# A change to a kernel

A Trainium2 kernel in raw Bass. Each change is traced through the code before it is run; then its result is given, and at the end why.

## The inputs

From the reference program:

~~~python
kernel_name = 'mk_flamingo_gated_d1_seqx_r4_15d10f'
~~~

The reference program's inputs, by name, type and shape:

~~~text
x: float32 [8, 100, 1024]
ctx_4096: float32 [8, 361, 1024]
g_xattn: float32 [1]
g_ffn: float32 [1]
L0_xattn_Wq: float32 [1024, 4096]
L0_xattn_Wk: float32 [1024, 1024]
L0_xattn_Wv: float32 [1024, 1024]
L0_xattn_Wo: float32 [4096, 1024]
L0_xattn_q_norm_w: float32 [128]
L0_xattn_k_norm_w: float32 [128]
L0_ffn_router_w: float32 [8, 1024]
L0_ffn_router_b: float32 [8]
L0_ffn_A: float32 [8, 16, 1024]
L0_ffn_Bm: float32 [8, 1024, 16]
~~~

## The kernel

This version passes the check below. Parts that the changes do not touch are left out, as marked.

~~~python
from contextlib import ExitStack
import numpy as np
import concourse.bass as bass
from concourse import mybir
F32 = mybir.dt.float32
F32R = mybir.dt.float32r
U32 = mybir.dt.uint32
ACT = mybir.ActivationFunctionType
ALU = mybir.AluOpType
AX = mybir.AxisListType
P = 128
B = 8
NQ = 100
NC = 361
NK = NC + NQ
NKE = NK + NK % 2
D = 1024
C = D // P
HD = 128
H = 32
G = 8
R = H // G
# ... lines 23 to 29 stand in the diff
TH = 2
TB = B // TH
TW = TB * NQ
E = 8
ER = 128
AE = ER + E
# ... lines 36 to 38 left out
def build(nc, x, ctxT, Wq, Wkv, Wo, AR, BmT, vecs, rows, out):
    with ExitStack() as ctx:
        def sem(name):
            return ctx.enter_context(nc.semaphore(name))
        def sb(stack, name, shape, dt=F32):
            return stack.enter_context(nc.sbuf_tensor(name, shape, dt))
        xnT_d = nc.dram_tensor("xnT_d", [B, P, C, NQ], F32).ap()
        q_d = nc.dram_tensor("q_d", [G, P, B, QW], F32).ap()
        at_d = nc.dram_tensor("at_d", [STAGES, GH, P, QW], F32).ap()
        ident = sb(ctx, "ident", [P, P])
# ... lines 49 to 66 left out
        mx = sb(ctx, "mx", [P, R])
        nm = sb(ctx, "nm", [P, R])
        rqs = sb(ctx, "rqs", [P, R])
        nrq = sb(ctx, "nrq", [P, R])
        rs = sb(ctx, "rs", [P, R])
        rr = sb(ctx, "rr", [P, R])
        with ExitStack() as a1:
            xa = sb(a1, "xa", [P, B, D])
            xT_raw = sb(a1, "xT_raw", [P, B, C, NQ])
# ... lines 76 to 84 stand in the diff
            wq_raw = sb(a2, "wq_raw", [P, 2, C, HD])
            wq_hi = sb(a2, "wq_hi", [P, 2, C, HD], F32R)
            wq_lo = sb(a2, "wq_lo", [P, 2, C, HD], F32R)
            qo = sb(a2, "qo", [P, B, R, NQ])
            sq = sb(a2, "sq", [P, TH, TW])
        with ExitStack() as b2:
            k_raw = sb(b2, "k_raw", [P, 2, KT, KW])
            v_raw = sb(b2, "v_raw", [P, 2, KT, KW])
            ksq = sb(b2, "ksq", [P, KW])
            w_raw = sb(b2, "w_raw", [P, 2, 2 * KW])
            q_raw = sb(b2, "q_raw", [P, QW])
            q_hi = sb(b2, "q_hi", [P, QW], F32R)
            q_lo = sb(b2, "q_lo", [P, QW], F32R)
            k_n = sb(b2, "k_n", [P, KT, HD])
# ... lines 99 to 102 left out
            pr = sb(b2, "pr", [P, 2, R, NK])
# ... lines 104 to 129 left out
        bst.close()
        c1 = ctx.enter_context(ExitStack())
        wo_raw = sb(c1, "wo_raw", [P, 2, R, 512])
        at_raw = sb(c1, "at_raw", [P, 2, TB, QW])
        wo_hi = sb(c1, "wo_hi", [P, 2, R, 512], F32R)
        wo_lo = sb(c1, "wo_lo", [P, 2, R, 512], F32R)
        at_hi = sb(c1, "at_hi", [P, 2, TB, QW], F32R)
# ... lines 137 to 142 stand in the diff
        tanh_done = sem("tanh_done")
        cffn_done = sem("cffn_done")
        x_in = [sem(f"x_in{b}") for b in range(B)]
# ... lines 146 to 151 left out
        xt_raw_done = sem("xt_raw_done")
        xt_hi_done = sem("xt_hi_done")
        xt_lo_done = sem("xt_lo_done")
        xnT_stored = sem("xnT_stored")
# ... lines 156 to 164 left out
        rqt_done = sem("rqt_done")
        rq_done = sem("rq_done")
        pad_done = sem("pad_done")
# ... lines 168 to 174 stand in the diff
        v_proj_done = sem("v_proj_done")
        k_raw_done = sem("k_raw_done")
        ksq_done = sem("ksq_done")
        v_raw_done = sem("v_raw_done")
# ... lines 179 to 193 left out
        mx_done = sem("mx_done")
        nm_done = sem("nm_done")
        exp_done = sem("exp_done")
# ... lines 197 to 203 left out
        ao_stored = [sem("ao_stored0"), sem("ao_stored1")]
# ... lines 205 to 237 left out
        def later(n, k):
            return not isinstance(n, int) or n >= k
        def stages(eng, stage):
            stage(0, 0, 0)
            with eng.Fori(1, 6, 2) as s:
                stage(s, 1, 0)
                stage(s + 1, 0, 0)
            stage(7, 1, 0)
            with eng.Fori(8, 13, 2) as s:
                stage(s, 0, 1)
                stage(s + 1, 1, 1)
            stage(14, 0, 1)
            stage(15, 1, 1)
        def projects(s):
            return not isinstance(s, int) or s + 1 < STAGES
# ... lines 253 to 260 stand in the diff
            sp.dma_start(rowc[:], rows).then_inc(consts_in, 16)
            for b in range(B):
                sp.dma_start(xa[0:NQ, b, :], x[b]).then_inc(x_in[b], 16)
                if b < 2:
                    sp.dma_start(wq_raw[:, b], Wq[b]).then_inc(wq_in[b], 16)
            for b in range(B):
                sp.wait_ge(xt_raw_done, b + 1)
                sp.dma_start(xnT_d[b], xT_raw[:, b]).then_inc(xnT_stored, 16)
            def queries(g):
                for i in range(R):
                    h = 4 * g + i
                    if isinstance(h, int) and h < H - 2 or not isinstance(h, int):
                        sp.wait_ge(wq_lo_done, h + 1)
                        sp.dma_start(wq_raw[:, i % 2], Wq[h + 2] if isinstance(h, int) else
                                     Wq[bass.ds(h + 2, 1)].rearrange("o p c n -> p (o c) n")).then_inc(wq_in[i % 2], 16)
                    if isinstance(g, int) and g == 0:
                        for c in (2 * i, 2 * i + 1):
                            if c >= 2:
                                sp.wait_ge(w_lo_done, c - 1)
                            sp.dma_start(wstage(c), Wkv[0, :, c]).then_inc(w_in[c % 2], 16)
                sp.wait_ge(qo_done, 8 * g + 8)
                if isinstance(g, int):
                    sp.dma_start(q_d[g], qo[:].rearrange("p b i q -> p b (i q)")).then_inc(qo_stored, 16)
                else:
# ... lines 285 to 308 stand in the diff
                    sp.wait_ge(q_lo_done, u)
                else:
                    sp.wait_ge(qo_stored, 16 * G)
                if isinstance(s, int):
                    src = q_d[half * GH + j, :, s % B]
                else:
                    src = q_d[half * GH + j, :, bass.ds(s - B * half, 1)].rearrange("p o q -> p (o q)")
                sp.dma_start(q_raw[:], src).then_inc(q_in, 16)
            def store_attn(s, j):
                u = 4 * s + j
                sp.wait_ge(ao_done, u + 1)
# ... lines 320 to 344 stand in the diff
                if later(m, 2):
                    sp.wait_ge(wo_lo_done, 2 * m - 2)
                if isinstance(gp, int):
                    g = 2 * gp + k
                    wsrc = Wo[nh, g]
                    asrc = at_g[g // GH, TB * th:TB * th + TB, g % GH].rearrange("b p q -> p b q")
                else:
                    wsrc = Wo[nh, bass.ds(2 * gp + k, 1)].rearrange("o p i n -> p (o i) n")
                    asrc = at_g[bass.ds(gp // 2, 1), TB * th:TB * th + TB, bass.ds(gp % 2 * 2 + k, 1)]\
                        .rearrange("h b o p q -> p (h b o) q")
                sp.dma_start(wo_raw[:, k], wsrc).then_inc(wo_in[k], 16)
                sp.dma_start(at_raw[:, k], asrc).then_inc(wo_in[k], 16)
            def combo(th, nh, first=0):
                if not first:
                    chunk(th, nh, 0, 0)
                    chunk(th, nh, 0, 1)
# ... lines 361 to 371 stand in the diff
                sp.dma_start(xr[0:NQ, t % 2], x[t]).then_inc(xr_in[t % 2], 16)
            def store(t):
                sp.wait_ge(x2_done, 2 * t + 2)
                sp.dma_start(out[t], x2[0:NQ, t % 2]).then_inc(x2_stored[t % 2], 16)
            sp.wait_ge(ao_stored[0], 16 * 2 * STAGES)
            sp.wait_ge(ao_stored[1], 16 * 2 * STAGES)
# ... lines 378 to 397 left out
        def _(pool):
            pool.memset(ident[:], 0.0).then_inc(pool_consts, 1)
# ... lines 400 to 439 left out
        def _(pe):
            def three(o, lh, ll, rh, rl, start, stop):
                pe.matmul(o, lh, rh, start=start, stop=False)
                pe.matmul(o, lh, rl, start=False, stop=False)
                return pe.matmul(o, ll, rh, start=False, stop=stop)
            pe.wait_ge(pool_consts, 5)
            for b in range(B):
                pe.wait_ge(xn_done, b + 1)
                if b >= 2:
                    pe.wait_ge(xt_raw_done, b - 1)
                for c in range(C):
                    bank = ps[4 + 2 * (b % 2) + c // 4]
                    mm = pe.transpose(bank[:, (c % 4) * NQ:(c % 4 + 1) * NQ], xa[0:NQ, b, c * P:(c + 1) * P],
                                      ident[0:NQ, 0:NQ])
                mm.then_inc(xt_done, 1)
            def squares(h, th, i):
# ... lines 456 to 458 left out
                for b in range(TB):
                    mm = pe.matmul(ps[4 + i % 2][0:NQ, TB * th + b:TB * th + b + 1],
                                   sq[:, th, b * NQ:(b + 1) * NQ], ones[:], start=True, stop=True)
                mm.then_inc(ss_done, 1)
            def queries(g):
                for i in range(R):
                    h = 4 * g + i
                    pe.wait_ge(wq_lo_done, h + 1)
                    for th in range(TH):
                        if isinstance(g, int) and g == 0 and i == 0:
                            pe.wait_ge(xt_lo_done, TB * (th + 1))
# ... lines 470 to 472 left out
                        for c in range(C):
                            mm = three(o, wq_hi[:, i % 2, c], wq_lo[:, i % 2, c],
                                       xT_hi[:, c, th * TW:(th + 1) * TW], xT_lo[:, c, th * TW:(th + 1) * TW],
                                       c == 0, c == C - 1)
                        mm.then_inc(q_done, 1)
# ... lines 478 to 485 left out
            def proj_chunk(s, j, half, n):
                v = 4 * s + 4 + j
                isv, cc = n // 4, 2 * (n % 4)
                if n == 0:
                    pe.wait_ge(kv_lo_done, v + 1)
                    if later(v, 1):
                        pe.wait_ge(ksq_done, v)
                if n == 4 and later(v, 1):
                    pe.wait_ge(v_raw_done, v)
# ... lines 495 to 501 stand in the diff
                    mm.then_inc(k_proj_done, 1)
                if n == 7:
                    mm.then_inc(v_proj_done, 1)
            def turn_keys(u):
                pe.wait_ge(kn_done, u + 1)
                if later(u, 1):
# ... lines 508 to 523 stand in the diff
                    pe.wait_ge(p_done, 4 * u + 4)
                a = 4 * u + t
                if later(a, 2):
# ... lines 527 to 533 stand in the diff
                if t == 0:
                    pe.wait_ge(v_lo_done, u + 1)
                    if later(u, 1):
                        pe.wait_ge(ao_done, u)
                r = ROWS[t]
                mm = three(ps[BPV][:, 0:QW], v_hi[0:r, t], v_lo[0:r, t], pT_hi[0:r, t], pT_lo[0:r, t],
                           t == 0, t == KT - 1)
                if t == KT - 1:
                    mm.then_inc(pv_done, 1)
            def slot(s, j, half, attend, project):
                u = 4 * s + j
                prev = attend and later(u, 1)
                par = (j + 1) % 2
                nhalf = 1 if isinstance(s, int) and s == B - 1 else half
# ... lines 548 to 571 stand in the diff
                c_(4)
                if attend:
                    scores(u, 2)
                if prev:
                    values(u - 1, 2)
                c_(5)
                if attend:
                    scores(u, 3)
# ... lines 580 to 588 left out
            last = 4 * STAGES - 1
# ... lines 590 to 594 left out
            def chunk(th, nh, gp, k, first=False, last=False):
                m = 16 * th + 8 * nh + 2 * gp + k
                pe.wait_ge(wo_lo_done, 2 * m + 2)
                for i in range(R):
                    for n in range(4):
                        mm = three(ps[n][:, 0:TW].rearrange("p (b q) -> p b q", b=TB),
                                   wo_hi[:, k, i, n * P:(n + 1) * P], wo_lo[:, k, i, n * P:(n + 1) * P],
                                   at_hi[:, k, :, i * NQ:(i + 1) * NQ], at_lo[:, k, :, i * NQ:(i + 1) * NQ],
                                   first and i == 0, last and i == R - 1)
                return mm
            def combo(th, nh):
# ... lines 606 to 609 left out
                for k in range(2):
                    chunk(th, nh, 0, k, first=k == 0).then_inc(wo_used, 1)
                with pe.Fori(1, G // 2 - 1) as gp:
                    for k in range(2):
                        chunk(th, nh, gp, k).then_inc(wo_used, 1)
                for k in range(2):
                    chunk(th, nh, G // 2 - 1, k, last=k == 1).then_inc(wo_used, 1)
            def turn_out(t):
# ... lines 618 to 623 left out
                for c in range(C):
                    mm = pe.transpose(ps[4 + c // 4][0:NQ, (c % 4) * P:(c % 4 + 1) * P],
                                      oT[:, c, (t % TB) * NQ:(t % TB + 1) * NQ], ident[:])
                mm.then_inc(t1_done, 1)
            def turn_y(t):
# ... lines 629 to 631 left out
                for c in range(C):
                    mm = pe.transpose(ps[6 + c // 4][:, (c % 4) * NQ:(c % 4 + 1) * NQ],
                                      y[0:NQ, t % 2, c * P:(c + 1) * P], ident[0:NQ, 0:NQ])
                mm.then_inc(t2_done, 1)
            def low_rank(t):
# ... lines 637 to 641 left out
                for c in range(C):
                    mm = pe.matmul(ps[0][0:NQ, 0:AE], yT[:, t % 2, c], ar[:, c], start=(c == 0), stop=(c == C - 1))
                mm.then_inc(ae_done, 1)
            def turn_h(t):
# ... lines 646 to 648 left out
                pe.transpose(ps[1][:, 0:NQ], hw[0:NQ], ident[0:NQ, 0:NQ]).then_inc(t3_done, 1)
# ... lines 650 to 669 left out
            pe.wait_ge(x2_done, 2 * TB)
# ... lines 671 to 674 left out
        def _(act):
            act.wait_ge(consts_in, 32)
            act.activation(gates_t[:], rowc[:, 0:2], ACT.Tanh).then_inc(tanh_done, 1)
            def wq_split(g, i):
# ... lines 679 to 682 left out
                act.activation(wq_hi[:, k], wq_raw[:, k], ACT.Copy).then_inc(wq_hi_done, 1)
            wq_split(0, 0)
            wq_split(0, 1)
            for b in range(B):
                act.wait_ge(xt_done, b + 1)
                for n in range(2):
# ... lines 689 to 694 stand in the diff
                    if c == 0:
                        act.wait_ge(xt_lo_done, B)
                        act.wait_ge(xnT_stored, 16 * B)
                elif c == 0:
                    act.wait_ge(v_proj_done, 4 * B)
                act.activation(w_hi[:, c], wstage(c) if half == 0 else w_raw[:, c % 2], ACT.Copy).then_inc(w_hi_done, 1)
            def queries(g):
                for i in range(R):
# ... lines 703 to 710 left out
                    if isinstance(g, int) and g == 0:
                        w_split(2 * i, 0)
                        w_split(2 * i + 1, 0)
            queries(0)
            with act.Fori(1, G - 1) as g:
                queries(g)
# ... lines 717 to 727 stand in the diff
            def q_split(u):
                act.wait_ge(q_in, 16 * (u + 1))
                if later(u, 1):
                    act.wait_ge(s_done, 4 * u)
                act.activation(q_hi[:], q_raw[:], ACT.Copy).then_inc(q_hi_done, 1)
            def slot(s, j, par, half, attend, project):
                u, v = 4 * s + j, 4 * s + 4 + j
                prev = attend and later(u, 1)
                def p_split(t):
                    act.wait_ge(pt_done, 4 * (u - 1) + t + 1)
                    act.activation(pT_hi[0:ROWS[t], t], ps[BPT[t % 2]][0:ROWS[t], 0:QW], ACT.Copy).then_inc(pT_hi_done, 1)
                def exps(i):
                    a = 4 * u + i
# ... lines 741 to 747 stand in the diff
                    act.activation(kT_hi[:], ps[BKT][:, 0:NKE], ACT.Copy).then_inc(kT_hi_done, 1)
# ... lines 749 to 765 stand in the diff
                        act.wait_ge(kn_done, 4 * s)
                    act.activation(k_raw[:, 1 - par, j], ps[BK][:, 0:KW], ACT.Copy).then_inc(k_raw_done, 1)
# ... lines 768 to 782 stand in the diff
                    act.wait_ge(v_raw_done, 4 * s + 4)
                    if prev:
                        act.wait_ge(pv_done, u)
                    act.activation(v_hi[:], v_raw[:, par, :, j * HD:(j + 1) * HD], ACT.Copy).then_inc(v_hi_done, 1)
                    if j + 1 < GH or projects(s):
                        q_split(u + 1)
                if project:
                    act.wait_ge(v_proj_done, v + 1)
                    if j == 0 and later(s, 1):
                        act.wait_ge(v_lo_done, 4 * s)
                    act.activation(v_raw[:, 1 - par, j], ps[BV][:, 0:KW], ACT.Copy).then_inc(v_raw_done, 1)
# ... lines 794 to 797 left out
            last = 4 * STAGES - 1
            for t in range(KT):
                act.wait_ge(pt_done, 4 * last + t + 1)
                act.activation(pT_hi[0:ROWS[t], t], ps[BPT[t % 2]][0:ROWS[t], 0:QW], ACT.Copy).then_inc(pT_hi_done, 1)
            act.wait_ge(pv_done, last + 1)
            act.wait_ge(ao_stored[1], 16 * (2 * STAGES - 1))
            act.activation(ao[:, 1], ps[BPV][:, 0:QW], ACT.Copy).then_inc(ao_done, 1)
            def chunk(th, nh, gp, k):
                m = 16 * th + 8 * nh + 2 * gp + k
                act.wait_ge(wo_in[k], 32 * (8 * th + 4 * nh + gp + 1))
                if later(m, 2):
                    act.wait_ge(wo_used, m - 1)
                act.activation(wo_hi[:, k], wo_raw[:, k], ACT.Copy).then_inc(wo_hi_done, 1)
                act.activation(at_hi[:, k], at_raw[:, k], ACT.Copy).then_inc(wo_hi_done, 1)
# ... lines 812 to 817 left out
            def accumulators(th, nh):
                act.wait_ge(wo_used, 16 * th + 8 * nh + 8)
                for n in (2, 3):
                    act.activation(oT[:, 4 * nh + n], ps[n][:, 0:TW], ACT.Copy).then_inc(oT_act, 1)
            def turned_y(t):
# ... lines 823 to 825 left out
                for n in range(2):
                    act.activation(yT[:, t % 2, 4 * n:4 * n + 4].rearrange("p c q -> p (c q)"), ps[6 + n][:, 0:4 * NQ],
                                   ACT.Copy).then_inc(yT_done, 1)
            def exps2(t):
# ... lines 830 to 832 left out
                act.activation(ex[0:NQ], top[0:NQ, 0:2], ACT.Exp, bias=ntop[0:NQ]).then_inc(ex_done, 1)
            def turned_h(t):
# ... lines 835 to 837 left out
                act.activation(hwT[:], ps[1][:, 0:NQ], ACT.Copy).then_inc(hwT_done, 1)
# ... lines 839 to 857 left out
        def _(dve):
# ... lines 859 to 863 left out
            def wq_split(k, h):
                dve.wait_ge(wq_hi_done, h + 1)
                dve.tensor_tensor(wq_lo[:, k], wq_raw[:, k], wq_hi[:, k], ALU.subtract).then_inc(wq_lo_done, 1)
            def stats(b):
                dve.wait_ge(x_in[b], 16)
                for n in range(2):
# ... lines 870 to 880 stand in the diff
            stats(0)
            for b in range(B):
                if b + 1 < B:
# ... lines 884 to 886 left out
                dve.tensor_scalar(xa[0:NQ, b], xa[0:NQ, b], mv[0:NQ, b, 0:1], rstd[0:NQ, b, 1:2],
                                  ALU.subtract, ALU.mult).then_inc(xn_done, 1)
# ... lines 889 to 894 left out
            def w_split(c, half):
                dve.wait_ge(w_hi_done, C * half + c + 1)
                src = wstage(c) if half == 0 else w_raw[:, c % 2]
                dve.tensor_tensor(w_lo[:, c], src, w_hi[:, c], ALU.subtract).then_inc(w_lo_done, 1)
# ... lines 899 to 904 left out
            def keep_rms(h, i):
                dve.wait_ge(rqt_done, h + 1)
                dst = rq[0:NQ, h] if isinstance(h, int) else rq[0:NQ, bass.ds(h, 1)].rearrange("p o b -> p (o b)")
                dve.tensor_scalar(dst, rqt[0:NQ, i % R], 1.0, None, ALU.mult).then_inc(rq_done, 1)
# ... lines 909 to 931 left out
                queries(g)
            queries(G - 1)
            mean_squares(H - 1, R - 1)
# ... lines 935 to 942 stand in the diff
            def normalise_keys(s, j, par):
                u = 4 * s + j
                dve.wait_ge(rk_done, 4 * s + 4)
                dve.wait_ge(k_raw_done, 4 * s + 4)
                if later(u, 1):
                    dve.wait_ge(kt_done, u)
                dve.tensor_tensor(k_n[:], k_raw[:, par, :, j * HD:(j + 1) * HD],
                                  rk[:, par, :, j:j + 1].to_broadcast([P, KT, HD]), ALU.mult).then_inc(kn_done, 1)
            def q_split(u):
                dve.wait_ge(q_hi_done, u + 1)
                dve.tensor_tensor(q_lo[:], q_raw[:], q_hi[:], ALU.subtract).then_inc(q_lo_done, 1)
            def query_scales(s, j, half):
                u = 4 * s + j
                if later(u, 1):
                    dve.wait_ge(exp_done, 4 * u)
                elif isinstance(u, int):
                    dve.wait_ge(rq_done, H)
                h0 = R * (half * GH + j)
                if isinstance(s, int):
                    src = rq[0:NQ, h0:h0 + R, s % B]
                else:
                    src = rq[0:NQ, h0:h0 + R, bass.ds(s - B * half, 1)].rearrange("p h o -> p (h o)")
                dve.tensor_scalar(rqs[0:NQ], src, 1.0, None, ALU.mult).then_inc(rqs_done, 1)
                dve.tensor_scalar(nrq[0:NQ], src, -1.0, None, ALU.mult).then_inc(nrq_done, 1)
            def slot(s, j, par, half, attend, project):
                u, v, w = 4 * s + j, 4 * s + 4 + j, 4 * s + 7 + j
                prev = attend and later(u, 1)
                def p_split(t):
                    dve.wait_ge(pT_hi_done, 4 * (u - 1) + t + 1)
                    dve.tensor_tensor(pT_lo[0:ROWS[t], t], ps[BPT[t % 2]][0:ROWS[t], 0:QW], pT_hi[0:ROWS[t], t],
                                      ALU.subtract).then_inc(pT_lo_done, 1)
# ... lines 974 to 980 stand in the diff
                    dve.wait_ge(mx_done, a + 1)
                    dve.tensor_tensor(nm[0:NQ, i:i + 1], mx[0:NQ, i:i + 1], nrq[0:NQ, i:i + 1], ALU.mult).then_inc(nm_done, 1)
                def scale(i):
                    a = 4 * u + i
                    dve.wait_ge(exp_done, a + 1)
                    dve.reciprocal(rr[0:NQ, i:i + 1], rs[0:NQ, i:i + 1]).then_inc(rr_done, 1)
                    dve.wait_ge(rr_done, a + 1)
# ... lines 988 to 1023 stand in the diff
                    kv_split(w, (j + 3) % 4)
# ... lines 1025 to 1036 stand in the diff
            normalise_keys(0, 0, 0)
            stages(dve, lambda s, par, half: [slot(s, j, par, half, True, projects(s)) for j in range(GH)])
            last = 4 * STAGES - 1
            for t in range(KT):
                dve.wait_ge(pT_hi_done, 4 * last + t + 1)
                dve.tensor_tensor(pT_lo[0:ROWS[t], t], ps[BPT[t % 2]][0:ROWS[t], 0:QW], pT_hi[0:ROWS[t], t],
                                  ALU.subtract).then_inc(pT_lo_done, 1)
            def chunk(th, nh, gp, k):
                m = 16 * th + 8 * nh + 2 * gp + k
                dve.wait_ge(wo_hi_done, 2 * m + 1)
                dve.tensor_tensor(wo_lo[:, k], wo_raw[:, k], wo_hi[:, k], ALU.subtract).then_inc(wo_lo_done, 1)
                dve.wait_ge(wo_hi_done, 2 * m + 2)
                dve.tensor_tensor(at_lo[:, k], at_raw[:, k], at_hi[:, k], ALU.subtract).then_inc(wo_lo_done, 1)
# ... lines 1050 to 1069 left out
            def norm(t):
# ... lines 1071 to 1074 left out
                dve.tensor_scalar(y[0:NQ, t % 2], x1[0:NQ, t % 3], mv[0:NQ, t, 0:1], mv2[0:NQ, t, 1:2],
                                  ALU.subtract, ALU.mult).then_inc(y_done, 1)
            def route(t):
# ... lines 1078 to 1087 left out
                dve.tensor_reduce(exs[0:NQ], ex[0:NQ], AX.X, ALU.add).then_inc(gate_step, 1)
# ... lines 1089 to 1135 left out
            experts(TB)
def kernel(x, ctx_4096, g_xattn, g_ffn, L0_xattn_Wq, L0_xattn_Wk, L0_xattn_Wv, L0_xattn_Wo,
           L0_xattn_q_norm_w, L0_xattn_k_norm_w, L0_ffn_router_w, L0_ffn_router_b, L0_ffn_A, L0_ffn_Bm):
# ... lines 1139 to 1147 stand in the diff
        "Wo": a(L0_xattn_Wo).reshape(G, R, HD, 2, 512).transpose(3, 0, 2, 1, 4),
        "AR": np.concatenate([a(L0_ffn_A).reshape(ER, D), a(L0_ffn_router_w)], axis=0)
                .T.reshape(C, P, AE).transpose(1, 0, 2),
        "BmT": a(L0_ffn_Bm).transpose(0, 2, 1).reshape(ER, D),
        "vecs": np.stack([a(L0_xattn_q_norm_w), a(L0_xattn_k_norm_w)], axis=1),
        "rows": np.broadcast_to(np.concatenate([a(g_xattn), a(g_ffn), a(L0_ffn_router_b),
                                                np.arange(E, dtype=np.float32)]), (P, 2 + 2 * E)),
# ... lines 1155 to 1161 left out
~~~

## The check

Each version is built for the chip and then run in the instruction-level simulator with its race detector on. The run must end, and the outputs must be finite and agree with the reference within bounds. A version can fail by a data race, a semaphore race, a deadlock, NaN or inf, wrong values, a read of memory that it has not written, or a refusal by the build. The simulator fills memory that was never written with NaN and refuses most reads of bytes that still belong to an earlier tile.

## Change 1, to the kernel above

~~~diff
--- before.py
+++ after.py
@@ -23,7 +23,9 @@
 HALVES = 2
 GH = G // HALVES
 KT = 4
-ROWS = [P, P, P, NK - 3 * P]
+ROWS = [121, 120, 120, NQ]
+OFF = [0, 121, 241, NC]
+RMAX = max(ROWS)
 QW = R * NQ
 KW = GH * HD
 STAGES = HALVES * B
@@ -76,9 +78,9 @@
         bst = ExitStack()
         w_hi = sb(bst, "w_hi", [P, C, 2 * KW], F32R)
         w_lo = sb(bst, "w_lo", [P, C, 2 * KW], F32R)
-        kv_raw = sb(bst, "kv_raw", [P, C, NK])
-        kv_hi = sb(bst, "kv_hi", [P, C, KT * P], F32R)
-        kv_lo = sb(bst, "kv_lo", [P, C, KT * P], F32R)
+        kv_raw = sb(bst, "kv_raw", [P, KT, C * RMAX])
+        kv_hi = sb(bst, "kv_hi", [P, KT, C, P], F32R)
+        kv_lo = sb(bst, "kv_lo", [P, KT, C, P], F32R)
         with ExitStack() as a2:
             xT_hi = sb(a2, "xT_hi", [P, C, B * NQ], F32R)
             xT_lo = sb(a2, "xT_lo", [P, C, B * NQ], F32R)
@@ -137,6 +139,8 @@
         at_lo = sb(c1, "at_lo", [P, 2, TB, QW], F32R)
         ps = [ctx.enter_context(nc.psum_tensor(f"bank{i}", [P, 512], F32)) for i in range(8)]
         BK, BV, BS, BPT, BPV, BKT = 0, 1, (2, 3), (4, 5), 6, 7
+        def sbank(i, last):
+            return (BS + (BK, BV))[i] if last else BS[i % 2]
         consts_in = sem("consts_in")
         pool_consts = sem("pool_consts")
         wqk_done = sem("wqk_done")
@@ -168,7 +172,7 @@
         w_in = [sem("w_in0"), sem("w_in1")]
         w_hi_done = sem("w_hi_done")
         w_lo_done = sem("w_lo_done")
-        kv_in = sem("kv_in")
+        kv_in = [sem(f"kv_in{t}") for t in range(KT)]
         kv_hi_done = sem("kv_hi_done")
         kv_lo_done = sem("kv_lo_done")
         k_proj_done = sem("k_proj_done")
@@ -253,8 +257,10 @@
         def splits(s, j):
             return not isinstance(s, int) or 4 * s + j + 7 < 4 * STAGES
         def wstage(c):
-            flat = kv_raw[:].rearrange("p c k -> p (c k)")
+            flat = kv_raw[:].rearrange("p t k -> p (t k)")
             return flat[:, (c % 2) * 2 * KW:(c % 2 + 1) * 2 * KW]
+        def raw_tile(t):
+            return kv_raw[:, t, 0:C * ROWS[t]].rearrange("p (c k) -> p c k", c=C)
         @block.sync
         def _(sp):
             sp.dma_start(qkw[:], vecs).then_inc(consts_in, 16)
@@ -285,24 +291,25 @@
                     sp.dma_start(q_d[bass.ds(g, 1)].rearrange("o p b q -> p (o b) q"),
                                  qo[:].rearrange("p b i q -> p b (i q)")).then_inc(qo_stored, 16)
             queries(0)
-            def load_kv(n):
+            def load_kv(n, t):
                 if later(n, 1):
-                    sp.wait_ge(kv_lo_done, 4 * n)
+                    sp.wait_ge(kv_lo_done, 4 * (n - 1) + t + 1)
+                dst = kv_raw[:, t, 0:C * ROWS[t]]
+                if t < KT - 1:
+                    cols = slice(C * OFF[t], C * (OFF[t] + ROWS[t]))
+                    src = ctxT[n % B, :, cols] if isinstance(n, int) else \
+                        ctxT[bass.ds(n % B, 1), :, cols].rearrange("o p k -> p (o k)")
                 else:
-                    sp.wait_ge(w_lo_done, C)
-                    sp.wait_ge(xnT_stored, 16 * B)
-                if isinstance(n, int):
-                    src, lat = ctxT[n % B], xnT_d[n % B]
-                else:
-                    src = ctxT[bass.ds(n % B, 1)].rearrange("o p c k -> p (o c) k")
-                    lat = xnT_d[bass.ds(n % B, 1)].rearrange("o p c k -> p (o c) k")
-                sp.dma_start(kv_raw[:, :, 0:NC], src).then_inc(kv_in, 16)
-                sp.dma_start(kv_raw[:, :, NC:NK], lat).then_inc(kv_in, 16)
-            load_kv(0)
+                    src = xnT_d[n % B].rearrange("p c k -> p (c k)") if isinstance(n, int) else \
+                        xnT_d[bass.ds(n % B, 1)].rearrange("o p c k -> p (o c k)")
+                sp.dma_start(dst, src).then_inc(kv_in[t], 16)
+            sp.wait_ge(w_lo_done, C)
+            sp.wait_ge(xnT_stored, 16 * B)
+            for t in range(KT):
+                load_kv(0, t)
             with sp.Fori(1, G - 1) as g:
                 queries(g)
             queries(G - 1)
-            load_kv(1)
             def load_q(s, j, half):
                 u = 4 * s + j
                 if later(u, 1):
@@ -320,25 +327,8 @@
                 dst = at_d[s, j] if isinstance(s, int) else at_d[bass.ds(s, 1), j].rearrange("o p q -> p (o q)")
                 sp.dma_start(dst, ao[:, j % 2]).then_inc(ao_stored[j % 2], 16)
             load_q(0, 0, 0)
-            def stage(s, par, half):
-                for j in range(GH):
-                    if j == 0 and isinstance(s, int) and s == B - 1:
-                        for c in range(C):
-                            if c >= 2:
-                                sp.wait_ge(w_lo_done, C + c - 1)
-                            sp.dma_start(w_raw[:, c % 2], Wkv[1, :, c]).then_inc(w_in[c % 2], 16)
-                    if j == 0 and splits(s, 1):
-                        load_kv(s + 2)
-                    if j + 1 < GH:
-                        load_q(s, j + 1, half)
-                    elif projects(s):
-                        last_of_half = isinstance(s, int) and s == B - 1
-                        load_q(s + 1, 0, 1 if last_of_half else half)
-                    if j >= 1:
-                        store_attn(s, j - 1)
-                    elif later(s, 1):
-                        store_attn(s - 1, GH - 1)
-            stages(sp, stage)
+            for t in range(KT):
+                load_kv(1, t)
             at_g = at_d.rearrange("(h b) g p q -> h b g p q", h=HALVES)
             def chunk(th, nh, gp, k):
                 m = 16 * th + 8 * nh + 2 * gp + k
@@ -361,11 +351,31 @@
                 with sp.Fori(1, G // 2) as gp:
                     chunk(th, nh, gp, 0)
                     chunk(th, nh, gp, 1)
-            sp.wait_ge(v_proj_done, 4 * STAGES)
-            sp.wait_ge(ao_stored[0], 16 * 2 * (STAGES - 1))
-            sp.wait_ge(ao_stored[1], 16 * 2 * (STAGES - 1))
-            chunk(0, 0, 0, 0)
-            chunk(0, 0, 0, 1)
+            def stage(s, par, half):
+                for j in range(GH):
+                    if j == 0 and isinstance(s, int) and s == B - 1:
+                        for c in range(C):
+                            if c >= 2:
+                                sp.wait_ge(w_lo_done, C + c - 1)
+                            sp.dma_start(w_raw[:, c % 2], Wkv[1, :, c]).then_inc(w_in[c % 2], 16)
+                    if splits(s, 1):
+                        load_kv(s + 2, j)
+                    if isinstance(s, int) and s == STAGES - 1 and j == 0:
+                        sp.wait_ge(v_proj_done, 4 * STAGES)
+                        sp.wait_ge(ao_stored[0], 32 * (B + TB))
+                        sp.wait_ge(ao_stored[1], 32 * (B + TB))
+                        chunk(0, 0, 0, 0)
+                        chunk(0, 0, 0, 1)
+                    if j + 1 < GH:
+                        load_q(s, j + 1, half)
+                    elif projects(s):
+                        last_of_half = isinstance(s, int) and s == B - 1
+                        load_q(s + 1, 0, 1 if last_of_half else half)
+                    if j >= 1:
+                        store_attn(s, j - 1)
+                    elif later(s, 1):
+                        store_attn(s - 1, GH - 1)
+            stages(sp, stage)
             sp.wait_ge(ao_done, 4 * STAGES)
             sp.dma_start(at_d[STAGES - 1, GH - 1], ao[:, 1]).then_inc(ao_stored[1], 16)
             def load_x(t):
@@ -495,7 +505,7 @@
                 for c in (cc, cc + 1):
                     if j == 0 and isv == 0:
                         pe.wait_ge(w_lo_done, C * half + c + 1)
-                    mm = three(ps[BV if isv else BK][:, 0:KW], kv_hi[:, c, j * P:(j + 1) * P], kv_lo[:, c, j * P:(j + 1) * P],
+                    mm = three(ps[BV if isv else BK][:, 0:KW], kv_hi[:, j, c], kv_lo[:, j, c],
                                w_hi[:, c, isv * KW:(isv + 1) * KW], w_lo[:, c, isv * KW:(isv + 1) * KW],
                                c == 0, c == C - 1)
                 if n == 3:
@@ -508,16 +518,21 @@
                     pe.wait_ge(kT_lo_done, u)
                 for t in range(KT):
                     r = ROWS[t] + (NKE - NK if t == KT - 1 else 0)
-                    mm = pe.transpose(ps[BKT][:, t * P:t * P + r], k_n[0:r, t, :], ident[0:r, 0:r])
+                    mm = pe.transpose(ps[BKT][:, OFF[t]:OFF[t] + r], k_n[0:r, t, :], ident[0:r, 0:r])
                 mm.then_inc(kt_done, 1)
-            def scores(u, i):
+            def scores(u, i, last=False):
                 if i == 0:
                     pe.wait_ge(kT_lo_done, u + 1)
                     pe.wait_ge(q_lo_done, u + 1)
                 a = 4 * u + i
-                if later(a, 2):
+                if last and u > 4 * (STAGES - 1):
+                    pe.wait_ge(exp_done, a - 3)
+                elif last and i >= 2:
+                    pe.wait_ge(v_raw_done, u)
+                    pe.wait_ge(ksq_done, u)
+                elif later(a, 2):
                     pe.wait_ge(exp_done, a - 1)
-                three(ps[BS[i % 2]][0:NQ, 0:NKE], q_hi[:, i * NQ:(i + 1) * NQ], q_lo[:, i * NQ:(i + 1) * NQ],
+                three(ps[sbank(i, last)][0:NQ, 0:NKE], q_hi[:, i * NQ:(i + 1) * NQ], q_lo[:, i * NQ:(i + 1) * NQ],
                       kT_hi[:], kT_lo[:], True, True).then_inc(s_done, 1)
             def turn_probs(u, par, t):
                 if t == 0:
@@ -527,7 +542,7 @@
                     pe.wait_ge(pT_lo_done, a - 1)
                 for i in range(R):
                     mm = pe.transpose(ps[BPT[t % 2]][0:ROWS[t], i * NQ:(i + 1) * NQ],
-                                      pr[0:NQ, par, i, t * P:t * P + ROWS[t]], ident[0:NQ, 0:NQ])
+                                      pr[0:NQ, par, i, OFF[t]:OFF[t] + ROWS[t]], ident[0:NQ, 0:NQ])
                 mm.then_inc(pt_done, 1)
             def values(u, t):
                 pe.wait_ge(pT_lo_done, 4 * u + t + 1)
@@ -548,24 +563,33 @@
                 def c_(n):
                     if project:
                         proj_chunk(s, j, nhalf, n)
+                if attend and not project:
+                    turn_keys(u)
+                    for i in range(R):
+                        scores(u, i, last=True)
+                    for t in range(KT + 1):
+                        if t < KT:
+                            turn_probs(u - 1, par, t)
+                        if t:
+                            values(u - 1, t - 1)
+                    return
+                c_(0)
                 if attend:
                     turn_keys(u)
-                c_(0)
                 if prev:
                     turn_probs(u - 1, par, 0)
                 c_(1)
+                if prev:
+                    turn_probs(u - 1, par, 1)
+                c_(2)
                 if attend:
                     scores(u, 0)
                 if prev:
-                    turn_probs(u - 1, par, 1)
-                c_(2)
-                if prev:
                     values(u - 1, 0)
+                    turn_probs(u - 1, par, 2)
+                c_(3)
                 if attend:
                     scores(u, 1)
-                if prev:
-                    turn_probs(u - 1, par, 2)
-                c_(3)
                 if prev:
                     values(u - 1, 1)
                     turn_probs(u - 1, par, 3)
@@ -689,6 +713,8 @@
                     ins = act.activation(xT_raw[:, b, 4 * n:4 * n + 4].rearrange("p c q -> p (c q)"),
                                          ps[4 + 2 * (b % 2) + n][:, 0:4 * NQ], ACT.Copy)
                 ins.then_inc(xt_raw_done, 1)
+                act.wait_ge(xt_raw_done, b + 1)
+                act.activation(xT_hi[:, :, b * NQ:(b + 1) * NQ], xT_raw[:, b], ACT.Copy).then_inc(xt_hi_done, 1)
             def w_split(c, half):
                 act.wait_ge(w_in[c % 2], 16 * (C // 2 * half + c // 2 + 1))
                 if half == 0:
@@ -717,11 +743,10 @@
             queries(G - 1)
             def kv_split(n, t):
                 w = 4 * n + t
-                act.wait_ge(kv_in, 32 * (n + 1))
+                act.wait_ge(kv_in[t], 16 * (n + 1))
                 if later(w, 4):
                     act.wait_ge(v_proj_done, w - 3)
-                act.activation(kv_hi[:, :, t * P:t * P + ROWS[t]], kv_raw[:, :, t * P:t * P + ROWS[t]],
-                               ACT.Copy).then_inc(kv_hi_done, 1)
+                act.activation(kv_hi[:, t, :, 0:ROWS[t]], raw_tile(t), ACT.Copy).then_inc(kv_hi_done, 1)
             act.wait_ge(pad_done, 1)
             for t in range(3):
                 kv_split(0, t)
@@ -741,7 +766,7 @@
                     act.wait_ge(nm_done, a + 1)
                     if i == 0 and later(u, 2):
                         act.wait_ge(pt_done, 4 * (u - 1))
-                    act.activation(pr[0:NQ, j % 2, i], ps[BS[i % 2]][0:NQ, 0:NK], ACT.Exp, bias=nm[0:NQ, i:i + 1],
+                    act.activation(pr[0:NQ, j % 2, i], ps[sbank(i, not project)][0:NQ, 0:NK], ACT.Exp, bias=nm[0:NQ, i:i + 1],
                                    scale=rqs[0:NQ, i:i + 1], accum_out=rs[0:NQ, i:i + 1]).then_inc(exp_done, 1)
                 if attend:
                     act.wait_ge(kt_done, u + 1)
@@ -749,17 +774,22 @@
                 if isinstance(s, int) and s == B - 1 and j == 0:
                     for c in range(C):
                         w_split(c, 1)
-                if prev:
+                if attend and not project:
+                    exps(0)
+                    exps(1)
+                    exps(2)
                     p_split(0)
+                    exps(3)
                     p_split(1)
-                if attend:
+                    p_split(2)
+                    p_split(3)
+                if attend and project:
+                    if prev:
+                        p_split(0)
+                        p_split(1)
                     exps(0)
-                if prev:
-                    p_split(2)
-                if attend:
-                    exps(1)
-                if prev:
-                    p_split(3)
+                    if prev:
+                        p_split(2)
                 if project:
                     act.wait_ge(k_proj_done, v + 1)
                     if j == 0 and later(s, 1):
@@ -768,15 +798,17 @@
                     if later(v, 1):
                         act.wait_ge(ssk_done, v)
                     act.activation(ksq[:], ps[BK][:, 0:KW], ACT.Square, scale=float(HD) ** -0.5).then_inc(ksq_done, 1)
-                if attend:
+                if attend and project:
+                    exps(1)
+                    if prev:
+                        p_split(3)
                     exps(2)
+                    exps(3)
                 if prev:
                     act.wait_ge(pv_done, u)
                     if later(u, 3):
                         act.wait_ge(ao_stored[1 - j % 2], 16 * (2 * s + (-1, 0, 0, 1)[j]))
                     act.activation(ao[:, 1 - j % 2], ps[BPV][:, 0:QW], ACT.Copy).then_inc(ao_done, 1)
-                if attend:
-                    exps(3)
                 if splits(s, j):
                     kv_split(s + 1 if j == 0 else s + 2, (j + 3) % 4)
                 if attend:
@@ -870,11 +902,11 @@
                     dve.bn_stats(bn6[0:NQ, b % 2, n], xa[0:NQ, b, n * 512:(n + 1) * 512]).then_inc(stats_done, 1)
                 dve.wait_ge(stats_done, 2 * b + 2)
                 dve.bn_aggr(mv[0:NQ, b], bn6[0:NQ, b % 2]).then_inc(aggr_done, 1)
-            dve.memset(kv_hi[:, :, NK:KT * P].bitcast(U32), 0)
-            dve.memset(kv_lo[:, :, NK:KT * P].bitcast(U32), 0).then_inc(pad_done, 1)
+            for t in range(KT):
+                dve.memset(kv_hi[:, t, :, ROWS[t]:P].bitcast(U32), 0)
+                ins = dve.memset(kv_lo[:, t, :, ROWS[t]:P].bitcast(U32), 0)
+            ins.then_inc(pad_done, 1)
             def latent_split(b):
-                dve.wait_ge(xt_raw_done, b + 1)
-                dve.tensor_copy(xT_hi[:, :, b * NQ:(b + 1) * NQ], xT_raw[:, b]).then_inc(xt_hi_done, 1)
                 dve.wait_ge(xt_hi_done, b + 1)
                 dve.tensor_tensor(xT_lo[:, :, b * NQ:(b + 1) * NQ], xT_raw[:, b], xT_hi[:, :, b * NQ:(b + 1) * NQ],
                                   ALU.subtract).then_inc(xt_lo_done, 1)
@@ -935,8 +967,8 @@
             keep_rms(H - 2, R - 2)
             def kv_split(w, t):
                 dve.wait_ge(kv_hi_done, w + 1)
-                dve.tensor_tensor(kv_lo[:, :, t * P:t * P + ROWS[t]], kv_raw[:, :, t * P:t * P + ROWS[t]],
-                                  kv_hi[:, :, t * P:t * P + ROWS[t]], ALU.subtract).then_inc(kv_lo_done, 1)
+                dve.tensor_tensor(kv_lo[:, t, :, 0:ROWS[t]], raw_tile(t), kv_hi[:, t, :, 0:ROWS[t]],
+                                  ALU.subtract).then_inc(kv_lo_done, 1)
             for t in range(3):
                 kv_split(t, t)
             keep_rms(H - 1, R - 1)
@@ -974,7 +1006,7 @@
                 def maxima(i):
                     a = 4 * u + i
                     dve.wait_ge(s_done, a + 1)
-                    dve.tensor_reduce(mx[0:NQ, i:i + 1], ps[BS[i % 2]][0:NQ, 0:NK], AX.X, ALU.max).then_inc(mx_done, 1)
+                    dve.tensor_reduce(mx[0:NQ, i:i + 1], ps[sbank(i, not project)][0:NQ, 0:NK], AX.X, ALU.max).then_inc(mx_done, 1)
                     if i == 0:
                         dve.wait_ge(nrq_done, u + 1)
                         dve.wait_ge(rqs_done, u + 1)
@@ -988,36 +1020,46 @@
                     dve.tensor_scalar(pr[0:NQ, j % 2, i], pr[0:NQ, j % 2, i], rr[0:NQ, i:i + 1], None,
                                       ALU.mult).then_inc(p_done, 1)
                 if attend:
+                    query_scales(s, j, half)
                     dve.wait_ge(kT_hi_done, u + 1)
                     dve.tensor_tensor(kT_lo[:], ps[BKT][:, 0:NKE], kT_hi[:], ALU.subtract).then_inc(kT_lo_done, 1)
-                    query_scales(s, j, half)
                 if isinstance(s, int) and s == B - 1 and j == 0:
                     for c in range(C):
                         w_split(c, 1)
-                if prev:
-                    p_split(0)
-                if attend:
+                if attend and not project:
+                    for i in range(R):
+                        maxima(i)
+                    if j + 1 < GH:
+                        normalise_keys(s, j + 1, par)
+                    for t in range(KT):
+                        p_split(t)
+                    for i in range(R):
+                        scale(i)
+                if attend and project:
+                    if prev:
+                        p_split(0)
+                    if j + 1 < GH:
+                        normalise_keys(s, j + 1, par)
+                    if prev:
+                        p_split(1)
                     maxima(0)
-                if prev:
-                    p_split(1)
-                if attend:
+                    if prev:
+                        p_split(2)
                     maxima(1)
-                if prev:
-                    p_split(2)
-                if attend:
                     scale(0)
-                if prev:
-                    p_split(3)
-                if attend:
-                    scale(1)
+                    if prev:
+                        p_split(3)
                 if project:
                     dve.wait_ge(ksq_done, v + 1)
                     if later(v, 4):
                         dve.wait_ge(msk_done, v - 3)
                     dve.tensor_reduce(ssk[:, j], ksq[:].rearrange("p (g d) -> p g d", g=GH), AX.X, ALU.add).then_inc(ssk_done, 1)
-                if attend:
+                if attend and project:
                     maxima(2)
+                    scale(1)
                     maxima(3)
+                    if j + 1 == GH:
+                        normalise_keys(s + 1, 0, 1 - par)
                     scale(2)
                     scale(3)
                 if splits(s, j):
@@ -1025,12 +1067,8 @@
                 if attend:
                     dve.wait_ge(v_hi_done, u + 1)
                     dve.tensor_tensor(v_lo[:], v_raw[:, par, :, j * HD:(j + 1) * HD], v_hi[:], ALU.subtract).then_inc(v_lo_done, 1)
-                    if j + 1 < GH:
+                    if j + 1 < GH or projects(s):
                         q_split(u + 1)
-                        normalise_keys(s, j + 1, par)
-                    elif projects(s):
-                        q_split(u + 1)
-                        normalise_keys(s + 1, 0, 1 - par)
             for j in range(KT):
                 slot(-1, j, 1, 0, False, True)
             q_split(0)
@@ -1139,9 +1177,11 @@
     import concourse.bacc as bacc
     from concourse.bass_utils import run_bass_kernel_spmd
     a = np.asarray
+    ctxT = a(ctx_4096).transpose(0, 2, 1).reshape(B, C, P, NC).transpose(0, 2, 1, 3)
     arrays = {
         "x": a(x),
-        "ctxT": a(ctx_4096).transpose(0, 2, 1).reshape(B, C, P, NC).transpose(0, 2, 1, 3),
+        "ctxT": np.concatenate([ctxT[..., OFF[t]:OFF[t] + ROWS[t]].reshape(B, P, C * ROWS[t]) for t in range(KT - 1)],
+                               axis=-1),
         "Wq": a(L0_xattn_Wq).reshape(C, P, H, HD).transpose(2, 1, 0, 3),
         "Wkv": np.concatenate([a(w).reshape(C, P, HALVES, KW).transpose(2, 1, 0, 3)
                                for w in (L0_xattn_Wk, L0_xattn_Wv)], axis=-1),
~~~

### Trace

1. Hunks in order.
- ROWS becomes [121,120,120,100], with new OFF and RMAX.
- kv_raw, kv_hi and kv_lo become tile-major; kv_raw grows.
- `sbank` lets the last stage's scores use banks 0 and 1.
- kv_in becomes one semaphore per tile. `wstage` and `raw_tile` view kv_raw.
- SP: `load_kv(n, t)` per tile; the first Wo chunk moves into stage 15.
- PE: projection operands and key/probability transposes use OFF; `scores` gets `last`. In `slot`, `c_(0)` moves ahead of `turn_keys(u)`, and there is a separate last-stage path.
- ACT: takes the xT_hi copy; kv_split is per tile; exps and p_splits are reordered.
- DVE: pad memsets, latent_split without its own copy, query_scales before kT_lo, maxima/scale/normalise_keys reordered.
- Host: ctxT is packed by tile.

2. Tiles. OFF 0, 121, 241, 361 with ROWS 121, 120, 120, 100 cover 461 columns. Does `turn_keys` read an unwritten row at t=3? r = 100 + 1 = 101, the output is columns 361:462, and k_n is multiplied over all 128 partitions. The zero-padded kv columns 100:128 feed that row. Closed by `dve.memset(kv_hi[:, t, :, ROWS[t]:P].bitcast(U32), 0)` and its kv_lo twin. The four output ranges are disjoint in bank 7.

3. Host packing. Tile t occupies columns C·OFF[t] to C·(OFF[t]+ROWS[t]): 0:968, 968:1928, 1928:2888. This matches the concatenation, with each piece ordered (c, k), as `raw_tile` reads it. Tile 3 takes xnT_d as (c k), 800 elements. These agree.

4. Space. kv_raw goes from 8·461·4 = 14752 to 4·968·4 = 15488 bytes, growth 736. The left-out allocations prevent a full total. `wstage` needs 2·1024 = 2048 elements of 3872, which fits. The overlay of w_hi/w_lo on xa/xT_raw keeps its addresses, since kv_raw follows them.

5. xT_hi on ACT. Does DVE now read xT_raw without an order? `dve.wait_ge(xt_hi_done, b + 1)` follows an ACT copy that itself follows `act.wait_ge(xt_raw_done, b + 1)`. That closes it.

6. kv loads. Tile t of n waits `kv_lo_done` ≥ 4(n−1)+t+1. DVE splits w = 0, 1, 2 first, then w = 4s+7+j in slot (s,j): slot (−1,0) gives 3, (−1,1) gives 4. So load (1,0) waits 1, load (1,3) waits 4 and load (2,0) waits 5, each being the split of the same slot's previous content. ACT reads after `kv_in[t]` ≥ 16(n+1), with one load in flight per semaphore. Is SP stuck at load (1,3)? It needs slot (−1,0)'s split, whose input is load (0,3), issued before queries(1), so it proceeds. At the end, `splits(s, 1)` is 4s+8 < 64, so s = 13 loads n = 15 and s = 14 loads nothing, which is right.

7. PE slot order in an ordinary trip, s=1, j=0, u=4, half 0. `c_(0)` runs `proj_chunk(s, j, 0, 0)`: it waits `kv_lo_done` ≥ 9 (w = 8, split in slot (0,1)) and, as j is 0 and isv is 0, `pe.wait_ge(w_lo_done, C * half + c + 1)`, that is 1 and 2. Half 0's eight splits were made during queries(0), so both are met. `turn_keys(4)` then follows. Nothing blocks.

8. PE slot order at s=7, j=0, u=28. `stage(7, 1, 0)` is a static call, so `nhalf = 1 if isinstance(s, int) and s == B - 1 else half` gives 1. Projection is on, since 8 < 16. `c_(0)` is now the first thing in the slot. Its c = 0 wait is `w_lo_done` ≥ 8·1 + 0 + 1 = 9. The count at that time is 8, from half 0. Who makes it 9?

9. The ninth increment comes from DVE `w_split(0, 1)`, which stands under `if isinstance(s, int) and s == B - 1 and j == 0:` in the DVE slot (7,0). Before that block, DVE runs `query_scales` (exp_done ≥ 112, met by slot 27) and then `dve.wait_ge(kT_hi_done, u + 1)`, i.e. ≥ 29. kT_hi_done 29 is incremented by ACT's `act.activation(kT_hi[:], ps[BKT][:, 0:NKE], ACT.Copy).then_inc(kT_hi_done, 1)`, which follows `act.wait_ge(kt_done, u + 1)`, also ≥ 29. kt_done 29 is the end of `turn_keys(28)` on PE.

10. Can `turn_keys(28)` run before that PE wait? In the changed slot it reads `c_(0)`, then `if attend: turn_keys(u)`. The wait for w_lo_done 9 is on the same PE instruction stream, ahead of it, and the Trainium skill gives each engine a single instruction stream with its own program counter. It describes a pull-ahead only for weight loads, with matmuls kept in program order, and nothing lets a later transpose pass a blocked wait.

11. Can half 1's split be reached another way? ACT's `w_split(c, 1)` sits after its own kT_hi copy, and DVE's `w_split(c, 1)` also waits `w_hi_done` ≥ 9 from ACT. So both engines are held by kt_done 29. SP's loads of `Wkv[1, :, c]` for c = 0, 1 go out, and c = 2 then waits w_lo_done ≥ 9 as well. No printed line increments w_lo_done elsewhere. The removed order had `turn_keys(u)` ahead of `c_(0)`, which is what let ACT and DVE pass to their splits. The cycle PE → DVE → ACT → PE is closed.

12. Does a failure come earlier than stage 7? In stages 0 to 6, ACT's p_split(0), p_split(1), exps(0) follow PE's probs 0, probs 1, scores 0. DVE's maxima(1) and scale(0) precede its ksq wait, and PE issues scores(1) without any ssk wait. `normalise_keys(s, j+1, par)` waits kt_done ≥ u+1, already given by this slot's turn_keys. The BPT banks are still guarded by pT_lo_done a−1. No earlier stop or unordered pair shows.

13. Last stage, briefly. Scores 2 and 3 of u = 60 go to banks 0 and 1 after `v_raw_done` ≥ 60 and `ksq_done` ≥ 60, projection being over. `at_d` for the first Wo chunk needs stages 8 to 11 stored, and 32·12 on each semaphore covers them. These are not reached.

14. Forecast: the run is expected to stop at stage 7, first head group, on every schedule. PE waits for w_lo_done 9, DVE for kT_hi_done 29 and ACT for kt_done 29. No other fault found is met before it.

Verdict before the run: it deadlocks (chance of passing: 3 in 100).

### Result

The version deadlocked.

~~~text
DeadlockException: Deadlock detected!
simulate(): machine quiescent with 29 timeline(s) still parked — deadlock:
  core 0 I-10778: parked on SemWait { wait: SyncWait { sync_type: semaphore, id: 156, ant_name: Some("kT_hi_done"), wait_mode: sem_ge_imm, wait_value: Some(29), wait_reg: None }, receive_overhead_ns: 7 }
  core 0 I-1119: parked on SemWait { wait: SyncWait { sync_type: semaphore, id: 151, ant_name: Some("ssk_done"), wait_mode: sem_ge_reg, wait_value: None, wait_reg: Some("Pool_tmp_1116") }, receive_overhead_ns: 35 }
  core 0 I-3559: parked on SemWait { wait: SyncWait { sync_type: semaphore, id: 139, ant_name: Some("w_lo_done"), wait_mode: sem_ge_imm, wait_value: Some(9), wait_reg: None }, receive_overhead_ns: 29 }
[cut]
~~~

## Trying a fix

Steps 8 to 11 found it: PE is parked on `w_lo_done` 9 and DVE on `kT_hi_done` 29; the cut message does not show ACT. `c_(0)` ahead of `turn_keys(28)` set it off. Only slot (7, 0) needs the keys first; elsewhere the new order can stay.

~~~diff
--- before.py
+++ after.py
@@ -574,6 +574,9 @@
                             values(u - 1, t - 1)
                     return
+                keys_first = isinstance(s, int) and s == B - 1 and j == 0
+                if keys_first:
+                    turn_keys(u)
                 c_(0)
-                if attend:
+                if attend and not keys_first:
                     turn_keys(u)
                 if prev:
~~~

`turn_keys(28)` needs `kn_done` 29 and `kT_lo_done` 28, both due from stage 6, so ACT and DVE reach their half 1 splits and `w_lo_done` passes 9. No count changes. The risk is the unreached last stage: `scores(60, 3)` waits `v_raw_done` 60 although bank 1 is last copied at 64. The wait for `kT_lo_done` 61, behind a later ACT copy, should order it. A pass is likely. Chance of passing: 83 in 100.

The patched version passed the check.

The run confirms that keys first in slot (7, 0) frees all engines and that the last stage ends without a race; the patched version was not run on a chip. The patch cures the fault and gives up the new order in that slot only. "PE is parked on `w_lo_done` 9" is one reading: SP's `sp.wait_ge(w_lo_done, C + c - 1)` also waits for 9 at c = 2.

## Why change 1 failed

The rule comes from the code, with the single instruction stream per engine that the Trainium skill gives: a wait may not precede, on its own stream, work that its increment depends on. Before the change, `turn_keys(u)` stood ahead of `c_(0)` in every slot, so ACT and DVE could reach their half 1 splits. On a chip the same waits would hang; not run.

The trace in hindsight. The forecast was right, and by the real cause. Steps 8 to 11 decided it, and they hold. The message confirms 9 and 29.

One claim of step 13 is false, off the deciding path. It says that the first Wo chunk needs stages 8 to 11, but `chunk(0, 0, 0, k)` has g = 0 or 1, so `at_g[g // GH, TB * th:TB * th + TB, g % GH]` reads half 0, stages 0 to 3; the wait covers these too. The waits for 60 in step 13 do not by themselves show that the last projection was read, since v_raw_done and ksq_done reach 64; the wait of `scores(60, 0)` for kT_lo_done 61, which follows ACT's slot 59, gives that order. Step 1 is false in one detail, also off the deciding path: on PE the projection operands index `kv_hi[:, j, c]`, and only the transposes use OFF.

Recounted: kv_raw grows 15488 − 14752 = 736 bytes; load (2,0) waits 5; w = 8 is split in slot (0,1); 32·12 covers stages 0 to 11.

Step 4 rested partly on left-out allocations, and step 11 on "no printed line". The pass of the patched version settles, for the simulator, the doubts of steps 2 to 6, 12 and 13. The trace named no second fault, and the run showed none.

To carry over. When a wait-bearing call is moved earlier on an engine's stream, check its special-case trips (here the weight switch at s=7, j=0): trace who makes each awaited count, and whether that producer needs work now queued behind the wait.
